# A change to a kernel

A Trainium2 kernel in Tile for eight cores. Each change is traced through the code before it is run; then its result is given, and at the end why.

## The inputs

From the reference program:

~~~python
kernel_name = 'mk_sandwich_d1_jaxref_r4_185ccd'
_drawn_inputs = setup_float32
def setup_float32(seed: int=0):
    np.random.seed(seed)
    _w = jnp.asarray
    def _L0_attn_setup():
        import jax, jax.numpy as jnp
        import numpy as np
        EMBED = 1024
        HEADS = 16
        HEAD_DIM = EMBED // HEADS
        ROT = 64
        B, S = (1, 512)
        MASK_VAL = -1000000000.0
        def _rotate_every_two(x):
            r = jnp.stack((x[..., 1::2], x[..., ::2]), axis=-1)
            return r.reshape(x.shape)
        def _fixed_pos_embedding(seq_len, rot_dim):
            inv_freq = 1.0 / 10000.0 ** (jnp.arange(0, rot_dim, 2, dtype=jnp.float32) / rot_dim)
            t = jnp.arange(seq_len, dtype=jnp.float32)
            sinusoid = jnp.einsum('i,j->ij', t, inv_freq)
            return (jnp.sin(sinusoid), jnp.cos(sinusoid))
        def _apply_rotary(x, sin, cos):
            sin = jnp.repeat(sin[None, :, None, :], 2, axis=3)
            cos = jnp.repeat(cos[None, :, None, :], 2, axis=3)
            return x * cos + _rotate_every_two(x) * sin
        key = jax.random.key(0)
        ks = jax.random.split(key, 5)
        sc = 0.02
        return {'hidden_states': jax.random.normal(ks[0], (B, S, EMBED), jnp.float32), 'Wq': jax.random.normal(ks[1], (EMBED, EMBED), jnp.float32) * sc, 'Wk': jax.random.normal(ks[2], (EMBED, EMBED), jnp.float32) * sc, 'Wv': jax.random.normal(ks[3], (EMBED, EMBED), jnp.float32) * sc, 'Wo': jax.random.normal(ks[4], (EMBED, EMBED), jnp.float32) * sc}
    _L0_attn_in = _L0_attn_setup()
    def _L0_ffn_setup():
        import jax, jax.numpy as jnp
        import numpy as np
        ALPHA = 32
        R = 16
        SCALING = ALPHA / R
        key = jax.random.key(0)
        k1, k2, k3, k4 = jax.random.split(key, 4)
        B_, S, D = (4, 512, 1024)
        H, r, O = (8, R, 1024)
        x = jax.random.normal(k1, (B_, S, D), dtype=jnp.float32)
        A = jax.random.normal(k2, (H, r, D), dtype=jnp.float32) * 0.02
        Bm = jax.random.normal(k3, (H, O, r), dtype=jnp.float32) * 0.02
        Wr = jax.random.normal(k4, (H, D), dtype=jnp.float32) * 0.02
        br = jnp.zeros((H,), dtype=jnp.float32)
        return {'x': x, 'A': A, 'B': Bm, 'Wr': Wr, 'br': br}
    _L0_ffn_in = _L0_ffn_setup()
    _d = {'L0_attn_hidden_states': _L0_attn_in['hidden_states'], 'L0_attn_Wq': _L0_attn_in['Wq'], 'L0_attn_Wk': _L0_attn_in['Wk'], 'L0_attn_Wv': _L0_attn_in['Wv'], 'L0_attn_Wo': _L0_attn_in['Wo'], 'L0_ffn_A': _L0_ffn_in['A'], 'L0_ffn_B': _L0_ffn_in['B'], 'L0_ffn_Wr': _L0_ffn_in['Wr'], 'L0_ffn_br': _L0_ffn_in['br']}
    _x0 = _d['L0_attn_hidden_states']
    _d['L0_attn_hidden_states'] = jax.random.normal(jax.random.fold_in(jax.random.key(0), 1), (4, 512, 1024), dtype=_x0.dtype)
    del _x0
    return _d
def setup_float32(seed=0):
    import zlib
    import numpy as np
    out = dict(_drawn_inputs(seed))
    spreads = {'L0_ffn_br': (0.0, 0.1)}
    factors = {}
    for name, (base, spread) in spreads.items():
        noise = np.random.default_rng([zlib.crc32(name.encode()), seed]).standard_normal(out[name].shape)
        drawn = base * np.exp(spread * noise) if base else spread * noise
        out[name] = jnp.asarray(drawn.astype(out[name].dtype))
    for name, factor in factors.items():
        out[name] = (out[name] * factor).astype(out[name].dtype)
    return out
def setup_inputs():
    return {k: jnp.asarray(v).astype(jnp.bfloat16) for k, v in setup_float32(0).items()}
~~~

## The kernel

This version passes the check below.

~~~python
import numpy as np
import ml_dtypes
from concourse import bass, mybir
from concourse.libnrt import (
    PhysicalAddress,
    get_dma_mask_from_physical,
    logical_to_physical_core_id,
)
ACT = mybir.ActivationFunctionType
OP = mybir.AluOpType
AX = mybir.AxisListType
ET = mybir.EngineType
BF = mybir.dt.bfloat16
F32 = mybir.dt.float32
EPS = 1e-5
NEG = -1.0e30
def input_shard_spec():
    return {
        "L0_attn_hidden_states": (("core_a", "core_b"), None, None),
        "L0_attn_Wq": (None, "hbm"),
        "L0_attn_Wk": (None, "hbm"),
        "L0_attn_Wv": (None, "hbm"),
    }
def _rope_table():
    inv = (1.0 / 10000.0 ** (np.arange(0, 64, 2, dtype=np.float32) / 64)).astype(np.float32)
    ang = np.arange(512, dtype=np.float32)[:, None] * inv[None, :]
    s, c = np.sin(ang), np.cos(ang)
    tab = np.zeros((128, 512), np.float32)
    for p in range(128):
        i = (p % 64) // 2
        tab[p] = (c[:, i] + s[:, i]) if p % 2 == 0 else (c[:, i] - s[:, i])
    return 0.25 * tab
def _consts():
    eye = np.eye(128, dtype=np.float32)
    basis = np.zeros((128, 128), np.float32)
    for i in range(0, 128, 2):
        basis[i, i] = basis[i, i + 1] = basis[i + 1, i] = 1.0
        basis[i + 1, i + 1] = -1.0
    r = np.arange(64)
    half = np.where(r[None, :] <= r[:, None], 0.0, NEG)
    lhs0, lhs1 = np.zeros((64, 128)), np.zeros((64, 128))
    lhs0[r, r] = 1.0
    lhs1[r[:63], 64 + r[:63]] = 1.0
    lhs1[63, 0:64] = 1.0
    rhs1 = half.copy()
    rhs1[63] = NEG
    low = np.tile(np.concatenate([lhs0, lhs1, half, rhs1], axis=1), (2, 1))
    return np.concatenate([eye, basis, low], axis=1).astype(ml_dtypes.bfloat16)
def _perm():
    eye = np.eye(128, dtype=np.float32)
    return np.concatenate([eye, np.roll(eye, 64, axis=1)], axis=0).astype(ml_dtypes.bfloat16)
def _pair():
    q = np.arange(128)
    same = np.where(q[:, None] % 64 == q[None, :] % 64, 1.0, 0.0)
    return np.stack([same / 2, np.eye(128) - same / 2, same / 1024], axis=1).astype(np.float32)
def _route(arm, rank):
    ph = logical_to_physical_core_id(arm.logical - arm.logical % 8 + rank, arm.node_id_4)
    return dict(
        pid=PhysicalAddress.from_phys(ph).pnc,
        routing_id=arm.pa.rid,
        dma_engine_mask=get_dma_mask_from_physical(arm.pa.phys, ph),
    )
def _engines(arm, src, dst):
    base = arm.logical - arm.logical % 8
    ps = logical_to_physical_core_id(base + src, arm.node_id_4)
    pd = logical_to_physical_core_id(base + dst, arm.node_id_4)
    return bin(get_dma_mask_from_physical(ps, pd)).count("1")
def kernel(tc, ins, outs):
    nc = tc.nc
    out = outs[0].ap().flatten_outer_dims()
    consts_d = nc.inline_tensor(_consts())
    rope_d = nc.inline_tensor(_rope_table())
    perm_d = nc.inline_tensor(_perm())
    pair_d = nc.inline_tensor(_pair())
    drams = dict(consts=consts_d, rope=rope_d, perm=perm_d, pair=pair_d)
    with (
        tc.sbuf_pool(name="w", bufs=1) as w,
        tc.sbuf_pool(name="wk", bufs=2) as wk,
        tc.sbuf_pool(name="sm", bufs=4) as sm,
        tc.psum_pool(name="ps", bufs=1) as ps,
    ):
        arecv = [w.tile([128, 4, 64], BF, name=f"arecv{t}") for t in range(4)]
        recv = [w.tile([128, 8, 512], BF, name=f"recv{t}") for t in range(4)]
        with tc.collective(
            replica_groups=[list(range(8))],
            shared_outs=[t[:] for t in arecv + recv],
            sems=8,
        ) as cc:
            _Kernel(tc, nc, ins, out, drams, w, wk, sm, ps, arecv, recv, cc).order()
class _Kernel:
    def __init__(self, tc, nc, ins, out, drams, w, wk, sm, ps, arecv, recv, cc):
        self.tc, self.nc, self.ins, self.out, self.d = tc, nc, ins, out, drams
        self.w, self.wk, self.sm, self.ps = w, wk, sm, ps
        self.arecv, self.recv, self.cc = arecv, recv, cc
    def load(self):
        nc, w, ins = self.nc, self.w, self.ins
        x = ins["L0_attn_hidden_states"]
        pid = nc.sync.partition_id()
        h = pid % 2
        self.xt = xt = w.tile([128, 4, 1024], BF, name="xt")
        self.cst = cst = w.tile([128, 5, 128], BF, name="cst")
        self.wv = w.tile([128, 8, 512], BF, name="wv")
        self.wkk = w.tile([128, 8, 512], BF, name="wkk")
        self.wq = w.tile([128, 8, 512], BF, name="wq")
        self.wo = w.tile([128, 8, 1024], BF, name="wo")
        self.rope = w.tile([128, 512], F32, name="rope")
        self.perm = w.tile([128, 128], BF, name="perm")
        self.pair = w.tile([128, 3, 128], F32, name="pair")
        self.xo = w.tile([128, 4, 512], BF, name="xo")
        self.bn = w.tile([128, 8, 128], BF, name="bn")
        self.an = w.tile([128, 1024], BF, name="an")
        self.wrn = w.tile([8, 1024], BF, name="wrn")
        self.brb = w.tile([128, 8], BF, name="brb")
        nc.scalar.preload_act_table_set("natural_log_exp_and_others")
        for t in range(2):
            nc.sync.dma_start(out=xt[:, t, :], in_=x[0, t * 128:(t + 1) * 128, :])
        nc.scalar.dma_start(out=cst[:], in_=self.d["consts"][:, :].rearrange("p (a c) -> p a c", a=5))
        v = ins["L0_attn_Wv"][:, :].rearrange("(k p) c -> p k c", p=128)
        for g in range(2):
            nc.sync.dma_start(out=self.wv[:, g * 4:(g + 1) * 4, :], in_=v[:, g * 4:(g + 1) * 4, :])
        for g in range(2):
            for tile, name in ((self.wkk, "L0_attn_Wk"), (self.wq, "L0_attn_Wq")):
                v = ins[name][:, :].rearrange("(k p) c -> p k c", p=128)
                nc.sync.dma_start(out=tile[:, :, g * 256:(g + 1) * 256], in_=v[:, :, g * 256:(g + 1) * 256])
            if g == 0:
                nc.sync.dma_start(out=self.rope[:], in_=self.d["rope"][:, :])
                for t in range(2, 4):
                    nc.sync.dma_start(out=xt[:, t, :], in_=x[0, t * 128:(t + 1) * 128, :])
        nc.sync.dma_start(out=self.an[:], in_=ins["L0_ffn_A"][:, :, :].rearrange("h r d -> (h r) d"))
        nc.sync.dma_start(out=self.wrn[:], in_=ins["L0_ffn_Wr"][:, :])
        nc.sync.dma_start(out=self.bn[:], in_=ins["L0_ffn_B"][:, :, :].rearrange("h (p i) r -> p h (i r)", p=128))
        nc.sync.dma_start(out=self.brb[:], in_=ins["L0_ffn_br"][:].unsqueeze(0).to_broadcast([128, 8]))
        nc.sync.dma_start(out=self.perm[:], in_=self.d["perm"][bass.ds(h * 128, 128), :])
        wod = ins["L0_attn_Wo"]
        for g in range(2):
            row = h * 512 if g == 0 else 512 - h * 512
            nc.sync.dma_start(
                out=self.wo[:, g * 4:(g + 1) * 4, :],
                in_=wod[bass.ds(row, 512), :].rearrange("(k p) c -> p k c", p=128),
            )
        nc.sync.dma_start(out=self.pair[:], in_=self.d["pair"][:, :, :])
        for t in range(4):
            for g in range(2):
                nc.sync.dma_start(out=self.xo[g * 64:(g + 1) * 64, t, :],
                                  in_=x[0, bass.ds(h * 64 + t * 128, 64), g * 512:(g + 1) * 512])
        self.ident, self.basis = cst[:, 0, :], cst[:, 1, :]
        self.eps = w.tile([128, 1], F32, name="eps")
        nc.gpsimd.memset(self.eps[:], EPS)
        self.vt = w.tile([128, 4, 512], BF, name="vt")
        self.xnT = w.tile([128, 8, 512], BF, name="xnT")
        self.kqT = w.tile([128, 4, 2, 512], BF, name="kqT")
    def bank(self, tag, shape, dt=F32, bufs=1):
        return self.ps.tile(shape, dt, name=tag, bufs=bufs)
    def wide(self, shape):
        self.turn += 1
        return self.bank("kq" if self.turn > 8 else ("kq", "y", "pp")[self.turn % 3], shape)
    def tr(self, shape):
        return self.ps.tile(shape, BF, name="tr")
    def rsqrt(self, v, eps=None):
        nc = self.nc
        lg = self.sm.tile([128, 1], F32, name="lg")
        nc.scalar.activation(lg[:], v, ACT.Ln, bias=self.eps[:] if eps is None else eps)
        rs = self.sm.tile([128, 1], F32, name="rs")
        nc.scalar.activation(rs[:], lg[:], ACT.Exp, scale=-0.5)
        return rs[:]
    def ln_stats(self, t):
        nc, sm, xt = self.nc, self.sm, self.xt
        st = sm.tile([128, 2, 6], F32, name="st")
        for g in range(2):
            nc.vector.bn_stats(st[:, g, :], xt[:, t, g * 512:(g + 1) * 512])
        mv = sm.tile([128, 2], F32, name="mv")
        nc.vector.bn_aggr(mv[:], st[:])
        r = self.rsqrt(mv[:, 1:2])
        xn = self.xn[t] = self.wk.tile([128, 1024], BF, name="xn", bufs=4)
        nc.vector.tensor_scalar(xn[:], xt[:, t, :], mv[:, 0:1], r, op0=OP.subtract, op1=OP.mult)
    def ln_flip(self, t):
        nc, xn = self.nc, self.xn[t]
        tr = self.bank("av" if t % 2 else "tr", [128, 8, 128], BF)
        for c in range(8):
            nc.tensor.transpose(tr[:, c, :], xn[:, c * 128:(c + 1) * 128], self.ident)
        nc.vector.tensor_copy(self.xnT[:, :, t * 128:(t + 1) * 128], tr[:])
    def vproj(self, t):
        nc = self.nc
        p = self.wide([128, 512])
        for c in range(8):
            nc.tensor.matmul(p[:], self.xnT[:, c, t * 128:(t + 1) * 128], self.wv[:, c, :], start=c == 0, stop=c == 7)
        nc.scalar.copy(self.vt[:, t, :], p[:])
    def kq_mm(self, j, u):
        nc = self.nc
        p = self.wide([128, 2, 256])
        for i, wt in enumerate((self.wkk, self.wq)):
            for c in range(8):
                nc.tensor.matmul(p[:, i, :], wt[:, c, j * 128:(j + 1) * 128], self.xnT[:, c, u * 256:(u + 1) * 256],
                                 start=c == 0, stop=c == 7)
        raw = self.wk.tile([128, 2, 256], BF, name="kqraw")
        nc.scalar.copy(raw[:], p[:])
        self.kqp[j, u] = p, raw
    def kq_rot(self, j, u):
        nc = self.nc
        p, raw = self.kqp.pop((j, u))
        nc.tensor.matmul(p[:].rearrange("p a b -> p (a b)"), self.basis, raw[:].rearrange("p a b -> p (a b)"),
                         start=True, stop=True)
        nc.vector.tensor_tensor(self.kqT[:, j, :, u * 256:(u + 1) * 256], p[:],
                                self.rope[:, u * 256:(u + 1) * 256].unsqueeze(1).to_broadcast([128, 2, 256]),
                                op=OP.mult)
    def scores(self, t, j):
        nc, kqT = self.nc, self.kqT
        if j == 0:
            self.ssum[t] = self.w.tile([128, 8], F32, name=f"ssum{t}")
        nk = 128 * (t + 1)
        s = [self.bank("s", [128, 512], bufs=3) for _ in range(2)]
        for e in range(2):
            r = slice(64 * e, 64 * e + 64)
            nc.tensor.matmul(s[e][:, 0:nk], kqT[r, j, 1, t * 128:(t + 1) * 128], kqT[r, j, 0, 0:nk],
                             start=True, stop=False, skip_group_check=True)
        for half in range(2):
            for e in range(2):
                r = slice(64 * e, 64 * e + 64)
                c0 = nk - 128 + 64 * half
                nc.tensor.matmul(s[e][:, c0:c0 + 64], self.cst[r, 2 + half, :],
                                 self.cst[r, 4, half * 64:(half + 1) * 64], start=False, stop=True,
                                 skip_group_check=True)
        p = self.wk.tile([128, 2, 512], BF, name="p", bufs=3)
        for e in range(2):
            nm = self.sm.tile([128, 1], F32, name="nm")
            nc.vector.tensor_reduce(nm[:], s[e][:, 0:nk], axis=AX.X, op=OP.max, negate=True)
            nc.scalar.activation(p[:, e, 0:nk], s[e][:, 0:nk], ACT.Exp, bias=nm[:],
                                 accum_out=self.ssum[t][:, 2 * j + e:2 * j + e + 1])
        self.probs[t, j] = p
    def flip(self, t, j):
        nc = self.nc
        p = self.probs.pop((t, j))
        tr = self.tr([128, 2, 4, 128])
        for e in range(2):
            for k in range(t + 1):
                nc.tensor.transpose(tr[:, e, k, :], p[:, e, k * 128:(k + 1) * 128], self.ident)
        pT = self.wk.tile([128, 2, 4, 128], BF, name="pT", bufs=3)
        if t > 1 and j % 2:
            nc.scalar.copy(pT[:, :, 0:t + 1, :], tr[:, :, 0:t + 1, :])
        else:
            nc.vector.tensor_copy(pT[:, :, 0:t + 1, :], tr[:, :, 0:t + 1, :])
        self.flips[t, j] = pT
    def values(self, t, j):
        nc = self.nc
        if j == 0:
            self.otok[t] = self.w.tile([128, 8, 64], BF, name=f"otok{t}")
        av = self.bank("av", [128, 2, 64])
        pT = self.flips.pop((t, j))
        for e in range(2):
            hd = 2 * j + e
            for k in range(t + 1):
                nc.tensor.matmul(av[:, e, :], pT[:, e, k, :], self.vt[:, k, hd * 64:(hd + 1) * 64],
                                 start=k == 0, stop=k == t, skip_group_check=True)
        rec = self.sm.tile([128, 2, 1], F32, name="rec")
        nc.vector.reciprocal(rec[:, :, 0], self.ssum[t][:, 2 * j:2 * j + 2])
        nc.vector.tensor_tensor(self.otok[t][:, 2 * j:2 * j + 2, :], av[:], rec[:].to_broadcast([128, 2, 64]),
                                op=OP.mult)
    def attn_close(self, t):
        nc, w = self.nc, self.w
        otok = self.otok[t]
        ot = otok[:].rearrange("p h d -> p (h d)")
        p = self.ps.tile([128, 4, 128], F32, name="tr")
        for c in range(4):
            nc.tensor.matmul(p[:, c, :], ot[:, c * 128:(c + 1) * 128], self.perm[:], start=True, stop=True,
                             skip_group_check=True)
        asend = w.tile([128, 4, 64], BF, name=f"asend{t}")
        aown = w.tile([128, 4, 64], BF, name=f"aown{t}")
        nc.vector.tensor_copy(asend[:], p[:, :, 64:128])
        nc.scalar.copy(aown[:], p[:, :, 0:64])
        return asend, aown
    def row_means(self):
        nc, w = self.nc, self.w
        self.amu = []
        for n, src in ((128, self.an), (8, self.wrn)):
            part = w.tile([n, 512], F32, name=f"apart{n}")
            nc.gpsimd.tensor_tensor(part[:], src[:, 0:512], src[:, 512:1024], op=OP.add)
            m = 256
            while m:
                nc.gpsimd.tensor_tensor(part[:, 0:m], part[:, 0:m], part[:, m:2 * m], op=OP.add)
                m //= 2
            self.amu.append(part[:, 0:1])
        self.bp = w.tile([128, 8, 8, 16], BF, name="bp")
        nc.gpsimd.tensor_copy(self.bp[:], self.bn[:].rearrange("p h (i r) -> p i h r", i=8))
    def prepare(self):
        nc, w = self.nc, self.w
        self.aw = aw = w.tile([128, 8, 136], BF, name="aw")
        self.bm = bm = w.tile([128, 1024], BF, name="bm")
        bp = self.bp
        for n, src, total in ((128, self.an, self.amu[0]), (8, self.wrn, self.amu[1])):
            mu = w.tile([n, 1], F32, name=f"amu{n}")
            nc.vector.tensor_scalar(mu[:], total, 1.0 / 1024.0, None, op0=OP.mult)
            nc.vector.tensor_scalar(src[:], src[:], mu[:], None, op0=OP.subtract)
        yield
        for n, src, col in ((128, self.an, 0), (8, self.wrn, 128)):
            tr = self.tr([128, 8, n])
            for c in range(8):
                nc.tensor.transpose(tr[:, c, :], src[:, c * 128:(c + 1) * 128], self.ident[0:n, 0:n])
            nc.vector.tensor_copy(aw[:, :, col:col + n], tr[:])
            yield
        mv = w.tile([128, 4, 2], F32, name="xomv")
        for t in range(4):
            st = self.sm.tile([128, 1, 6], F32, name="sto")
            nc.vector.bn_stats(st[:, 0, :], self.xo[:, t, :])
            nc.vector.bn_aggr(mv[:, t, :], st[:])
        yield
        p = self.bank("pp", [128, 8])
        nc.tensor.matmul(p[:], self.pair[:, 0, :], mv[:].rearrange("p a b -> p (a b)"), start=True, stop=True)
        self.mx = w.tile([128, 8], F32, name="mx")
        nc.vector.tensor_copy(self.mx[:], p[:])
        tr = self.tr([128, 8, 128])
        for i in range(8):
            nc.tensor.transpose(tr[:, i, :], bp[:, i, :, :].rearrange("p h r -> p (h r)"), self.ident)
        bsum = w.tile([128, 1], F32, name="bsum")
        braw = w.tile([128, 8, 128], BF, name="braw")
        nc.scalar.activation(braw[:], tr[:], ACT.Copy, accum_out=bsum[:])
        bmu = w.tile([128, 1], F32, name="bmu")
        nc.vector.tensor_scalar(bmu[:], bsum[:], 1.0 / 1024.0, None, op0=OP.mult)
        nc.vector.tensor_scalar(bm[:].rearrange("q (p i) -> q i p", i=8), braw[:], bmu[:], None, op0=OP.subtract)
        yield
        yield
        tr = self.tr([128, 8, 128])
        for c in range(8):
            nc.tensor.transpose(tr[:, c, :], bm[:, c * 128:(c + 1) * 128], self.ident)
        bT = w.tile([128, 8, 128], BF, name="bT")
        nc.vector.tensor_copy(bT[:], tr[:])
        yield
        g = self.bank("pp", [128, 128])
        for c in range(8):
            nc.tensor.matmul(g[:], bT[:, c, :], bT[:, c, :], start=c == 0, stop=c == 7)
        self.gram = w.tile([128, 2, 128], BF, name="gram")
        nc.vector.tensor_scalar(self.gram[:, 0, :], g[:], 1.0 / 1024.0, None, op0=OP.mult)
        nc.vector.scalar_tensor_tensor(self.gram[:, 1, :], g[:], 1.0 / 1024.0, self.gram[:, 0, :], op0=OP.mult,
                                       op1=OP.subtract)
    def post(self, t, aown):
        nc, sm, wk = self.nc, self.sm, self.wk
        yt, pt = (("y", "pp"), ("y", "pp"), ("kq", "s"), ("s", "s"))[t]
        nb = 3 if yt == "s" else 1
        y = self.bank(yt, [128, 512], bufs=nb)[:]
        pp = self.bank(pt, [128, 512], bufs=3 if pt == "s" else 1)[:]
        for c in range(8):
            src = aown if c < 4 else self.arecv[t]
            for g in range(2):
                nc.tensor.matmul(y[g * 64:(g + 1) * 64, :], src[:, c % 4, :], self.wo[:, c, g * 512:(g + 1) * 512],
                                 start=c == 0, stop=c == 7, skip_group_check=True)
        yield
        st = sm.tile([128, 1, 6], F32, name="sto")
        nc.vector.bn_stats(st[:, 0, :], y)
        mv = sm.tile([128, 2], F32, name="mv")
        nc.vector.bn_aggr(mv[:], st[:])
        nc.tensor.matmul(pp[:, 0:2], self.pair[:, 0, :], mv[:], start=True, stop=True, skip_group_check=True)
        nc.tensor.matmul(pp[:, 2:3], self.pair[:, 1, :], mv[:, 0:1], start=True, stop=True, skip_group_check=True)
        yield
        md = sm.tile([128, 3], F32, name="md")
        nc.vector.tensor_copy(md[:], pp[:, 0:3])
        v1 = sm.tile([128, 1], F32, name="v1")
        nc.vector.scalar_tensor_tensor(v1[:], md[:, 2:3], md[:, 2:3], md[:, 1:2], op0=OP.mult, op1=OP.add)
        r1 = self.rsqrt(v1[:])
        x1 = wk.tile([128, 512], BF, name="x1")
        nc.vector.scalar_tensor_tensor(x1[:], y, r1, self.xo[:, t, :], op0=OP.mult, op1=OP.add)
        m1 = sm.tile([128, 1], F32, name="m1")
        nc.vector.scalar_tensor_tensor(m1[:], md[:, 0:1], r1, self.mx[:, 2 * t:2 * t + 1], op0=OP.mult, op1=OP.add)
        tr = self.bank(yt, [128, 4, 128], BF, nb)
        for c in range(4):
            nc.tensor.transpose(tr[:, c, :], x1[:, c * 128:(c + 1) * 128], self.ident)
        x1T = wk.tile([128, 4, 128], BF, name="x1T")
        nc.vector.tensor_copy(x1T[:], tr[:])
        yield
        sq = sm.tile([128, 1], F32, name="sq")
        junk = wk.tile([128, 512], BF, name="junk2")
        nc.scalar.activation(junk[:], x1[:], ACT.Square, scale=-1.0, bias=m1[:], accum_out=sq[:])
        nc.tensor.matmul(pp[:, 4:5], self.pair[:, 2, :], sq[:], start=True, stop=True, skip_group_check=True)
        r2 = self.rsqrt(pp[:, 4:5])
        w2 = sm.tile([128, 1], F32, name="w2")
        nc.vector.tensor_scalar(w2[:], pp[:, 4:5], EPS, EPS / 256.0, op0=OP.add, op1=OP.mult)
        xc = wk.tile([128, 512], BF, name="xc")
        nc.vector.tensor_scalar(xc[:], x1[:], m1[:], self.mx[:, 2 * t:2 * t + 1], op0=OP.subtract, op1=OP.add)
        lw = pp[:, 8:144]
        for c in range(8):
            for dup in range(2):
                nc.tensor.matmul(lw[dup * 64:(dup + 1) * 64, :], x1T[:, c % 4, (c // 4) * 64:(c // 4 + 1) * 64],
                                 self.aw[:, c, :], start=c == 0, stop=c == 7, skip_group_check=True)
        z = sm.tile([128, 8], F32, name="z")
        nc.vector.scalar_tensor_tensor(z[:], lw[:, 128:136], r2, self.brb[:], op0=OP.mult, op1=OP.add)
        nz = sm.tile([128, 1], F32, name="nz")
        nc.vector.tensor_reduce(nz[:], z[:], axis=AX.X, op=OP.max, negate=True)
        ez = sm.tile([128, 8, 1], F32, name="ez")
        sz = sm.tile([128, 1], F32, name="sz")
        nc.scalar.activation(ez[:, :, 0], z[:], ACT.Exp, bias=nz[:], accum_out=sz[:])
        lo = wk.tile([128, 8, 16], BF, name="lo")
        nc.vector.tensor_tensor(lo[:], lw[:, 0:128].rearrange("p (h r) -> p h r", h=8),
                                ez[:].to_broadcast([128, 8, 16]), op=OP.mult)
        lof = lo[:].rearrange("p h r -> p (h r)")
        e3 = sm.tile([128, 1], F32, name="e3")
        nc.gpsimd.tensor_scalar(e3[:], sz[:], sz[:], w2[:], op0=OP.mult, op1=OP.mult)
        yield
        trl = self.bank(yt, [128, 128], BF, nb)
        nc.tensor.transpose(trl[:], lof, self.ident)
        loT = wk.tile([128, 128], BF, name="loT")
        nc.vector.tensor_copy(loT[:], trl[:])
        yield
        u = pp[:, 144:272]
        for i in range(2):
            nc.tensor.matmul(u, loT[:], self.gram[:, i, :], start=i == 0, stop=i == 1, skip_group_check=True)
        f = self.bank(yt, [128, 512], bufs=nb)[:]
        for g in range(2):
            nc.tensor.matmul(f[g * 64:(g + 1) * 64, :], loT[:, g * 64:(g + 1) * 64], self.bm[:, g * 512:(g + 1) * 512],
                             start=True, stop=True, skip_group_check=True)
        junk = wk.tile([128, 128], F32, name="junk3")
        q = sm.tile([128, 1], F32, name="q")
        nc.vector.tensor_tensor_reduce(junk[:], u, lof, 1.0, 0.0, OP.mult, OP.add, q[:])
        r3 = self.rsqrt(q[:], e3[:])
        nc.vector.scalar_tensor_tensor(self.recv[t][:, 0, :], f, r3, xc[:], op0=OP.mult, op1=OP.add)
    def exchange(self, xt=None, asend=None, gts=()):
        nc, cc = self.nc, self.cc
        outv = self.out.rearrange("(b t h k) c -> t k b h c", b=4, t=4, h=2)
        for arm in self.tc.SwitchCoreId([ET.Pool, ET.SP, ET.Activation] if gts else [ET.Pool]):
            r = arm.logical % 8
            if asend is not None:
                cc.remote_dma(self.arecv[xt][:], asend[:], remote_sem=cc.sems[xt], **_route(arm, r ^ 1))
                cc.wait_inc(cc.sems[xt], _engines(arm, r ^ 1, r), acquire=[self.arecv[xt][:]])
            for gt in gts:
                rv = self.recv[gt]
                if r:
                    cc.remote_dma(rv[:, r, :], rv[:, 0, :], remote_sem=cc.sems[4 + gt], **_route(arm, 0))
                    continue
                cc.wait_inc(cc.sems[4 + gt], sum(_engines(arm, q, 0) for q in range(1, 8)), acquire=[rv[:, 1:8, :]])
                for n in range(4):
                    g, hh = n // 2, n % 2
                    eng = nc.scalar if g and gt == 3 else nc.sync
                    eng.dma_start(out=outv[gt, :, :, hh, g * 512:(g + 1) * 512],
                                  in_=rv[g * 64:(g + 1) * 64, hh::2, :])
    def warm(self, n, tag="tr"):
        if not n:
            return
        d = self.bank(tag, [128, 512], bufs=3 if tag == "s" else 1)
        for _ in range(n):
            self.nc.tensor.matmul(d[:], self.dummy[:, 0:128], self.dummy[:], start=True, stop=True,
                                  skip_group_check=True)
    def order(self):
        self.kqp, self.probs, self.flips, self.ssum, self.otok, self.alive, self.posts = {}, {}, {}, {}, {}, [], []
        self.turn, self.xn = 0, {}
        self.dummy = self.w.tile([128, 512], BF, name="dummy")
        self.nc.vector.memset(self.dummy[:], 0.0)
        self.load()
        with self.tc.manual_schedule(engines={ET.PE, ET.Activation}):
            self.first()
        self.rest()
    def first(self):
        self.warm(11, "s")
        for t in range(2):
            self.ln_stats(t)
        self.ln_flip(0)
        self.warm(3, "s")
        self.ln_flip(1)
        for t in range(2):
            self.vproj(t)
        self.kq_mm(0, 0)
        for t in range(2, 4):
            self.ln_stats(t)
        self.kq_mm(1, 0)
        self.kq_rot(0, 0)
        self.kq_mm(2, 0)
        self.kq_rot(1, 0)
        self.row_means()
        for n in range(7):
            self.step(n)
    def advance(self):
        for g in list(self.posts):
            if next(g, self) is self:
                self.posts.remove(g)
    def rest(self):
        for n in range(7, 19):
            self.step(n)
        with self.tc.manual_schedule(engines={ET.PE}):
            while len(self.posts) > 1:
                self.advance()
                self.warm(1)
            self.exchange(gts=[2])
            while self.posts:
                self.advance()
                self.warm(2)
        self.exchange(gts=[3])
    def fill(self, n):
        if n in (1, 2):
            self.ln_flip(n + 1)
            if n == 1:
                self.kq_rot(3, 0)
            self.vproj(n + 1)
        kq = {0: (3, 0), 3: (0, 1), 5: (1, 1), 7: (2, 1), 9: (3, 1)}.get(n)
        if kq:
            self.kq_mm(*kq)
        rot = {0: (2, 0), 4: (0, 1), 6: (1, 1), 8: (2, 1), 10: (3, 1)}.get(n)
        if rot:
            self.kq_rot(*rot)
        if n == 4:
            self.posts.append(self.prepare())
        for _ in range(1 if n < 5 or n > 14 else 2):
            self.advance()
    def step(self, n):
        its = [(0, 0), (0, 1), (0, 2), (0, 3), (1, 0), (1, 1), (1, 2), (1, 3), (2, 0), (2, 1), (3, 0), (2, 2), (2, 3),
               (3, 1), (3, 2), (3, 3)]
        if n < 16:
            self.scores(*its[n])
        if 2 <= n < 18:
            self.flip(*its[n - 2])
        self.fill(n)
        if n >= 3:
            t, j = its[n - 3]
            self.values(t, j)
            if j == 3:
                asend, aown = self.attn_close(t)
                self.exchange(t, asend, [t - 2] if t >= 2 else [])
                self.alive.append((t, aown))
        if self.alive and (not self.posts or self.alive[0][0] >= 2):
            self.posts.append(self.post(*self.alive.pop(0)))
~~~

## The check

Each version is built for the chip and then run in the instruction-level simulator with its race detector on. The run must end, and the outputs must be finite and agree with the reference within bounds. A version can fail by a data race, a semaphore race, a deadlock, NaN or inf, wrong values, a read of memory that it has not written, or a refusal by the build. The simulator fills memory that was never written with NaN and refuses most reads of bytes that still belong to an earlier tile. Tile gives a tile its slot at its first write; tiles of one tag take their slots in the order in which the code first writes them, while other ready work may be reordered; a deadlock over slots is found when the kernel is built.

## Change 1, to the kernel above

~~~diff
--- before.py
+++ after.py
@@ -52,7 +52,7 @@
 def _pair():
     q = np.arange(128)
     same = np.where(q[:, None] % 64 == q[None, :] % 64, 1.0, 0.0)
-    return np.stack([same / 2, np.eye(128) - same / 2, same / 1024], axis=1).astype(np.float32)
+    return np.stack([same / 2, same / 1024], axis=1).astype(np.float32)
 def _route(arm, rank):
     ph = logical_to_physical_core_id(arm.logical - arm.logical % 8 + rank, arm.node_id_4)
     return dict(
@@ -105,7 +105,7 @@
         self.wo = w.tile([128, 8, 1024], BF, name="wo")
         self.rope = w.tile([128, 512], F32, name="rope")
         self.perm = w.tile([128, 128], BF, name="perm")
-        self.pair = w.tile([128, 3, 128], F32, name="pair")
+        self.pair = w.tile([128, 2, 128], F32, name="pair")
         self.xo = w.tile([128, 4, 512], BF, name="xo")
         self.bn = w.tile([128, 8, 128], BF, name="bn")
         self.an = w.tile([128, 1024], BF, name="an")
@@ -259,7 +259,7 @@
         nc, w = self.nc, self.w
         otok = self.otok[t]
         ot = otok[:].rearrange("p h d -> p (h d)")
-        p = self.ps.tile([128, 4, 128], F32, name="tr")
+        p = self.bank(("y", "kq", "y", "tr")[t], [128, 4, 128])
         for c in range(4):
             nc.tensor.matmul(p[:, c, :], ot[:, c * 128:(c + 1) * 128], self.perm[:], start=True, stop=True,
                              skip_group_check=True)
@@ -268,61 +268,79 @@
         nc.vector.tensor_copy(asend[:], p[:, :, 64:128])
         nc.scalar.copy(aown[:], p[:, :, 0:64])
         return asend, aown
-    def row_means(self):
+    def row_sums(self):
         nc, w = self.nc, self.w
-        self.amu = []
-        for n, src in ((128, self.an), (8, self.wrn)):
-            part = w.tile([n, 512], F32, name=f"apart{n}")
-            nc.gpsimd.tensor_tensor(part[:], src[:, 0:512], src[:, 512:1024], op=OP.add)
+        self.wsum = w.tile([128, 8, 1], F32, name="wsum")
+        self.asum = w.tile([128, 1, 1], F32, name="asum")
+        self.rsum = w.tile([8, 1, 1], F32, name="rsum")
+        for n, r, src, dst in ((128, 1, self.an[:].unsqueeze(1), self.asum[:]),
+                               (8, 1, self.wrn[:].unsqueeze(1), self.rsum[:]),
+                               (128, 4, self.wo[:, 4:8, :], self.wsum[:, 4:8, :])):
+            part = self.wk.tile([n, r, 512], F32, name=f"part{n}{r}", bufs=1)
+            nc.gpsimd.tensor_tensor(part[:], src[:, :, 0:512], src[:, :, 512:1024], op=OP.add)
             m = 256
             while m:
-                nc.gpsimd.tensor_tensor(part[:, 0:m], part[:, 0:m], part[:, m:2 * m], op=OP.add)
+                nc.gpsimd.tensor_tensor(dst if m == 1 else part[:, :, 0:m], part[:, :, 0:m], part[:, :, m:2 * m],
+                                        op=OP.add)
                 m //= 2
-            self.amu.append(part[:, 0:1])
-        self.bp = w.tile([128, 8, 8, 16], BF, name="bp")
-        nc.gpsimd.tensor_copy(self.bp[:], self.bn[:].rearrange("p h (i r) -> p i h r", i=8))
+            if n == 8:
+                self.bp = w.tile([128, 8, 8, 16], BF, name="bp")
+                nc.gpsimd.tensor_copy(self.bp[:], self.bn[:].rearrange("p h (i r) -> p i h r", i=8))
+    def wo_sum(self, c):
+        junk = self.wk.tile([128, 1024], BF, name="junk")
+        self.nc.scalar.activation(junk[:], self.wo[:, c, :], ACT.Copy, accum_out=self.wsum[:, c, :])
+    def center(self, n, src, total):
+        nc = self.nc
+        mu = self.w.tile([n, 1], F32, name=f"amu{n}")
+        nc.vector.tensor_scalar(mu[:], total, 1.0 / 1024.0, None, op0=OP.mult)
+        nc.vector.tensor_scalar(src[:], src[:], mu[:], None, op0=OP.subtract)
     def prepare(self):
         nc, w = self.nc, self.w
         self.aw = aw = w.tile([128, 8, 136], BF, name="aw")
         self.bm = bm = w.tile([128, 1024], BF, name="bm")
-        bp = self.bp
-        for n, src, total in ((128, self.an, self.amu[0]), (8, self.wrn, self.amu[1])):
-            mu = w.tile([n, 1], F32, name=f"amu{n}")
-            nc.vector.tensor_scalar(mu[:], total, 1.0 / 1024.0, None, op0=OP.mult)
-            nc.vector.tensor_scalar(src[:], src[:], mu[:], None, op0=OP.subtract)
-        yield
-        for n, src, col in ((128, self.an, 0), (8, self.wrn, 128)):
-            tr = self.tr([128, 8, n])
-            for c in range(8):
-                nc.tensor.transpose(tr[:, c, :], src[:, c * 128:(c + 1) * 128], self.ident[0:n, 0:n])
-            nc.vector.tensor_copy(aw[:, :, col:col + n], tr[:])
-            yield
         mv = w.tile([128, 4, 2], F32, name="xomv")
-        for t in range(4):
+        def stats(t):
             st = self.sm.tile([128, 1, 6], F32, name="sto")
             nc.vector.bn_stats(st[:, 0, :], self.xo[:, t, :])
             nc.vector.bn_aggr(mv[:, t, :], st[:])
-        yield
-        p = self.bank("pp", [128, 8])
-        nc.tensor.matmul(p[:], self.pair[:, 0, :], mv[:].rearrange("p a b -> p (a b)"), start=True, stop=True)
-        self.mx = w.tile([128, 8], F32, name="mx")
-        nc.vector.tensor_copy(self.mx[:], p[:])
-        tr = self.tr([128, 8, 128])
+        self.center(128, self.an, self.asum[:, 0, :])
+        yield
+        tr = self.bank("y", [128, 8, 128], BF)
+        for c in range(8):
+            nc.tensor.transpose(tr[:, c, :], self.an[:, c * 128:(c + 1) * 128], self.ident)
+        nc.vector.tensor_copy(aw[:, :, 0:128], tr[:])
+        self.wo_sum(0)
+        yield
+        self.center(8, self.wrn, self.rsum[:, 0, :])
+        tr = self.bank("pp", [128, 8, 128], BF)
         for i in range(8):
-            nc.tensor.transpose(tr[:, i, :], bp[:, i, :, :].rearrange("p h r -> p (h r)"), self.ident)
+            nc.tensor.transpose(tr[:, i, :], self.bp[:, i, :, :].rearrange("p h r -> p (h r)"), self.ident)
         bsum = w.tile([128, 1], F32, name="bsum")
         braw = w.tile([128, 8, 128], BF, name="braw")
         nc.scalar.activation(braw[:], tr[:], ACT.Copy, accum_out=bsum[:])
+        stats(0)
+        yield
+        tr = self.bank("y", [128, 8, 8], BF)
+        for c in range(8):
+            nc.tensor.transpose(tr[:, c, :], self.wrn[:, c * 128:(c + 1) * 128], self.ident[0:8, 0:8])
+        nc.vector.tensor_copy(aw[:, :, 128:136], tr[:])
+        self.wo_sum(1)
+        yield
         bmu = w.tile([128, 1], F32, name="bmu")
         nc.vector.tensor_scalar(bmu[:], bsum[:], 1.0 / 1024.0, None, op0=OP.mult)
         nc.vector.tensor_scalar(bm[:].rearrange("q (p i) -> q i p", i=8), braw[:], bmu[:], None, op0=OP.subtract)
         yield
-        yield
-        tr = self.tr([128, 8, 128])
+        self.wo_sum(2)
+        stats(1)
+        yield
+        tr = self.bank("y", [128, 8, 128], BF)
         for c in range(8):
             nc.tensor.transpose(tr[:, c, :], bm[:, c * 128:(c + 1) * 128], self.ident)
         bT = w.tile([128, 8, 128], BF, name="bT")
         nc.vector.tensor_copy(bT[:], tr[:])
+        yield
+        self.wo_sum(3)
+        stats(2)
         yield
         g = self.bank("pp", [128, 128])
         for c in range(8):
@@ -331,54 +349,69 @@
         nc.vector.tensor_scalar(self.gram[:, 0, :], g[:], 1.0 / 1024.0, None, op0=OP.mult)
         nc.vector.scalar_tensor_tensor(self.gram[:, 1, :], g[:], 1.0 / 1024.0, self.gram[:, 0, :], op0=OP.mult,
                                        op1=OP.subtract)
+        stats(3)
+        yield
+        self.wb = w.tile([128, 8, 2], BF, name="wb")
+        nc.vector.tensor_scalar(self.wb[:, :, 0:1], self.wsum[:], -1.0 / 1024.0, None, op0=OP.mult)
+        nc.vector.scalar_tensor_tensor(self.wb[:, :, 1:2], self.wsum[:], -1.0 / 1024.0, self.wb[:, :, 0:1],
+                                       op0=OP.mult, op1=OP.subtract)
+        p = self.bank("pp", [128, 8])
+        nc.tensor.matmul(p[:], self.pair[:, 0, :], mv[:].rearrange("p a b -> p (a b)"), start=True, stop=True)
+        self.nmx = w.tile([128, 8], F32, name="nmx")
+        nc.vector.tensor_scalar(self.nmx[:], p[:], -1.0, None, op0=OP.mult)
     def post(self, t, aown):
         nc, sm, wk = self.nc, self.sm, self.wk
-        yt, pt = (("y", "pp"), ("y", "pp"), ("kq", "s"), ("s", "s"))[t]
+        yt, pt = (("y", "pp"), ("kq", "pp"), ("y", "s"), ("s", "s"))[t]
         nb = 3 if yt == "s" else 1
         y = self.bank(yt, [128, 512], bufs=nb)[:]
-        pp = self.bank(pt, [128, 512], bufs=3 if pt == "s" else 1)[:]
-        for c in range(8):
-            src = aown if c < 4 else self.arecv[t]
+        for c in range(8):
+            if c == 4:
+                yield
+                yield
+                pp = self.bank(pt, [128, 512], bufs=3 if pt == "s" else 1)[:]
+                for k in range(8):
+                    for g in range(2):
+                        nc.tensor.matmul(pp[g * 64:(g + 1) * 64, 0:2], (aown if k < 4 else self.arecv[t])[:, k % 4, :],
+                                         self.wb[:, k, :], start=k == 0, stop=k == 7, skip_group_check=True)
             for g in range(2):
-                nc.tensor.matmul(y[g * 64:(g + 1) * 64, :], src[:, c % 4, :], self.wo[:, c, g * 512:(g + 1) * 512],
-                                 start=c == 0, stop=c == 7, skip_group_check=True)
-        yield
-        st = sm.tile([128, 1, 6], F32, name="sto")
-        nc.vector.bn_stats(st[:, 0, :], y)
-        mv = sm.tile([128, 2], F32, name="mv")
-        nc.vector.bn_aggr(mv[:], st[:])
-        nc.tensor.matmul(pp[:, 0:2], self.pair[:, 0, :], mv[:], start=True, stop=True, skip_group_check=True)
-        nc.tensor.matmul(pp[:, 2:3], self.pair[:, 1, :], mv[:, 0:1], start=True, stop=True, skip_group_check=True)
-        yield
-        md = sm.tile([128, 3], F32, name="md")
-        nc.vector.tensor_copy(md[:], pp[:, 0:3])
-        v1 = sm.tile([128, 1], F32, name="v1")
-        nc.vector.scalar_tensor_tensor(v1[:], md[:, 2:3], md[:, 2:3], md[:, 1:2], op0=OP.mult, op1=OP.add)
-        r1 = self.rsqrt(v1[:])
+                nc.tensor.matmul(y[g * 64:(g + 1) * 64, :], (aown if c < 4 else self.arecv[t])[:, c % 4, :],
+                                 self.wo[:, c, g * 512:(g + 1) * 512], start=c == 0, stop=c == 7,
+                                 skip_group_check=True)
+        nmy = sm.tile([128, 1], F32, name="nmy")
+        nc.vector.tensor_reduce(nmy[:], pp[:, 0:2], axis=AX.X, op=OP.add)
+        yield
+        sq = sm.tile([128, 1], F32, name="sq")
+        junk = wk.tile([128, 512], BF, name="junk2")
+        nc.scalar.activation(junk[:], y, ACT.Square, bias=nmy[:], accum_out=sq[:])
+        yield
+        nc.tensor.matmul(pp[:, 4:5], self.pair[:, 1, :], sq[:], start=True, stop=True, skip_group_check=True)
+        r1 = self.rsqrt(pp[:, 4:5])
+        yield
         x1 = wk.tile([128, 512], BF, name="x1")
         nc.vector.scalar_tensor_tensor(x1[:], y, r1, self.xo[:, t, :], op0=OP.mult, op1=OP.add)
         m1 = sm.tile([128, 1], F32, name="m1")
-        nc.vector.scalar_tensor_tensor(m1[:], md[:, 0:1], r1, self.mx[:, 2 * t:2 * t + 1], op0=OP.mult, op1=OP.add)
+        nc.vector.scalar_tensor_tensor(m1[:], nmy[:], r1, self.nmx[:, 2 * t:2 * t + 1], op0=OP.mult, op1=OP.add)
+        yield
         tr = self.bank(yt, [128, 4, 128], BF, nb)
         for c in range(4):
             nc.tensor.transpose(tr[:, c, :], x1[:, c * 128:(c + 1) * 128], self.ident)
+        sq = sm.tile([128, 1], F32, name="sq")
+        junk = wk.tile([128, 512], BF, name="junk2")
+        nc.scalar.activation(junk[:], x1[:], ACT.Square, bias=m1[:], accum_out=sq[:])
         x1T = wk.tile([128, 4, 128], BF, name="x1T")
         nc.vector.tensor_copy(x1T[:], tr[:])
         yield
-        sq = sm.tile([128, 1], F32, name="sq")
-        junk = wk.tile([128, 512], BF, name="junk2")
-        nc.scalar.activation(junk[:], x1[:], ACT.Square, scale=-1.0, bias=m1[:], accum_out=sq[:])
-        nc.tensor.matmul(pp[:, 4:5], self.pair[:, 2, :], sq[:], start=True, stop=True, skip_group_check=True)
-        r2 = self.rsqrt(pp[:, 4:5])
-        w2 = sm.tile([128, 1], F32, name="w2")
-        nc.vector.tensor_scalar(w2[:], pp[:, 4:5], EPS, EPS / 256.0, op0=OP.add, op1=OP.mult)
         xc = wk.tile([128, 512], BF, name="xc")
-        nc.vector.tensor_scalar(xc[:], x1[:], m1[:], self.mx[:, 2 * t:2 * t + 1], op0=OP.subtract, op1=OP.add)
+        nc.vector.tensor_scalar(xc[:], x1[:], m1[:], self.nmx[:, 2 * t:2 * t + 1], op0=OP.add, op1=OP.subtract)
+        yield
+        nc.tensor.matmul(pp[:, 6:7], self.pair[:, 1, :], sq[:], start=True, stop=True, skip_group_check=True)
+        r2 = self.rsqrt(pp[:, 6:7])
         lw = pp[:, 8:144]
         for c in range(8):
             for dup in range(2):
                 nc.tensor.matmul(lw[dup * 64:(dup + 1) * 64, :], x1T[:, c % 4, (c // 4) * 64:(c // 4 + 1) * 64],
                                  self.aw[:, c, :], start=c == 0, stop=c == 7, skip_group_check=True)
+        yield
         z = sm.tile([128, 8], F32, name="z")
         nc.vector.scalar_tensor_tensor(z[:], lw[:, 128:136], r2, self.brb[:], op0=OP.mult, op1=OP.add)
         nz = sm.tile([128, 1], F32, name="nz")
@@ -386,6 +419,9 @@
         ez = sm.tile([128, 8, 1], F32, name="ez")
         sz = sm.tile([128, 1], F32, name="sz")
         nc.scalar.activation(ez[:, :, 0], z[:], ACT.Exp, bias=nz[:], accum_out=sz[:])
+        w2 = sm.tile([128, 1], F32, name="w2")
+        nc.vector.tensor_scalar(w2[:], pp[:, 6:7], EPS, EPS / 256.0, op0=OP.add, op1=OP.mult)
+        yield
         lo = wk.tile([128, 8, 16], BF, name="lo")
         nc.vector.tensor_tensor(lo[:], lw[:, 0:128].rearrange("p (h r) -> p h r", h=8),
                                 ez[:].to_broadcast([128, 8, 16]), op=OP.mult)
@@ -409,11 +445,12 @@
         q = sm.tile([128, 1], F32, name="q")
         nc.vector.tensor_tensor_reduce(junk[:], u, lof, 1.0, 0.0, OP.mult, OP.add, q[:])
         r3 = self.rsqrt(q[:], e3[:])
+        yield
         nc.vector.scalar_tensor_tensor(self.recv[t][:, 0, :], f, r3, xc[:], op0=OP.mult, op1=OP.add)
     def exchange(self, xt=None, asend=None, gts=()):
         nc, cc = self.nc, self.cc
         outv = self.out.rearrange("(b t h k) c -> t k b h c", b=4, t=4, h=2)
-        for arm in self.tc.SwitchCoreId([ET.Pool, ET.SP, ET.Activation] if gts else [ET.Pool]):
+        for arm in self.tc.SwitchCoreId([ET.Pool] + ([ET.SP] if gts else []) + ([ET.Activation] if 3 in gts else [])):
             r = arm.logical % 8
             if asend is not None:
                 cc.remote_dma(self.arecv[xt][:], asend[:], remote_sem=cc.sems[xt], **_route(arm, r ^ 1))
@@ -437,14 +474,17 @@
             self.nc.tensor.matmul(d[:], self.dummy[:, 0:128], self.dummy[:], start=True, stop=True,
                                   skip_group_check=True)
     def order(self):
-        self.kqp, self.probs, self.flips, self.ssum, self.otok, self.alive, self.posts = {}, {}, {}, {}, {}, [], []
+        self.kqp, self.probs, self.flips, self.ssum, self.otok, self.aown, self.posts = {}, {}, {}, {}, {}, {}, []
+        self.closing = None
         self.turn, self.xn = 0, {}
         self.dummy = self.w.tile([128, 512], BF, name="dummy")
         self.nc.vector.memset(self.dummy[:], 0.0)
         self.load()
-        with self.tc.manual_schedule(engines={ET.PE, ET.Activation}):
+        with self.tc.manual_schedule(engines={ET.PE, ET.Activation, ET.DVE}):
             self.first()
-        self.rest()
+            for n in range(19):
+                self.step(n)
+            self.tail()
     def first(self):
         self.warm(11, "s")
         for t in range(2):
@@ -461,24 +501,20 @@
         self.kq_rot(0, 0)
         self.kq_mm(2, 0)
         self.kq_rot(1, 0)
-        self.row_means()
-        for n in range(7):
-            self.step(n)
+        self.row_sums()
     def advance(self):
         for g in list(self.posts):
             if next(g, self) is self:
                 self.posts.remove(g)
-    def rest(self):
-        for n in range(7, 19):
-            self.step(n)
-        with self.tc.manual_schedule(engines={ET.PE}):
-            while len(self.posts) > 1:
-                self.advance()
-                self.warm(1)
-            self.exchange(gts=[2])
-            while self.posts:
-                self.advance()
-                self.warm(2)
+    def tail(self):
+        self.exchange(gts=[1])
+        while len(self.posts) > 1:
+            self.advance()
+            self.warm(1)
+        self.exchange(gts=[2])
+        while self.posts:
+            self.advance()
+            self.warm(1)
         self.exchange(gts=[3])
     def fill(self, n):
         if n in (1, 2):
@@ -486,30 +522,38 @@
             if n == 1:
                 self.kq_rot(3, 0)
             self.vproj(n + 1)
-        kq = {0: (3, 0), 3: (0, 1), 5: (1, 1), 7: (2, 1), 9: (3, 1)}.get(n)
+        rot = {0: (2, 0), 4: (0, 1), 5: (1, 1), 6: (2, 1), 8: (3, 1)}.get(n)
+        if rot:
+            self.kq_rot(*rot)
+        kq = {0: (3, 0), 3: (0, 1), 4: (1, 1), 5: (2, 1), 7: (3, 1)}.get(n)
         if kq:
             self.kq_mm(*kq)
-        rot = {0: (2, 0), 4: (0, 1), 6: (1, 1), 8: (2, 1), 10: (3, 1)}.get(n)
-        if rot:
-            self.kq_rot(*rot)
-        if n == 4:
+        if n == 3:
             self.posts.append(self.prepare())
-        for _ in range(1 if n < 5 or n > 14 else 2):
-            self.advance()
     def step(self, n):
         its = [(0, 0), (0, 1), (0, 2), (0, 3), (1, 0), (1, 1), (1, 2), (1, 3), (2, 0), (2, 1), (3, 0), (2, 2), (2, 3),
                (3, 1), (3, 2), (3, 3)]
         if n < 16:
             self.scores(*its[n])
+        if self.closing is not None:
+            self.close(self.closing)
+            self.closing = None
+        start = {7: 0, 12: 1, 17: 2}.get(n)
+        if start is not None:
+            self.posts.append(self.post(start, self.aown[start]))
         if 2 <= n < 18:
             self.flip(*its[n - 2])
         self.fill(n)
+        self.advance()
         if n >= 3:
             t, j = its[n - 3]
             self.values(t, j)
             if j == 3:
-                asend, aown = self.attn_close(t)
-                self.exchange(t, asend, [t - 2] if t >= 2 else [])
-                self.alive.append((t, aown))
-        if self.alive and (not self.posts or self.alive[0][0] >= 2):
-            self.posts.append(self.post(*self.alive.pop(0)))
+                self.closing = t
+        if n == 18:
+            self.close(3)
+            self.posts.append(self.post(3, self.aown[3]))
+        self.advance()
+    def close(self, t):
+        asend, self.aown[t] = self.attn_close(t)
+        self.exchange(t, asend, [0] if t == 2 else [])
~~~

### Trace

1. The hunks in order.
 - `_pair` drops its middle matrix, and the `pair` tile becomes [128, 2, 128].
 - `attn_close` takes its bank from `("y", "kq", "y", "tr")[t]`.
 - `row_means` becomes `row_sums`, adding `asum`, `rsum`, `wsum` and wk tags `part1281`, `part81`, `part1284`. `wo_sum` and `center` are new.
 - `prepare` is re-cut over banks "y" and "pp" and adds `wb` and `nmx`.
 - `post` gets new tags, takes the mean from `wb`, the variance from a Square, and has 13 yields.
 - `exchange` switches Activation only if 3 is in `gts`.
 - `order` puts PE, Activation and DVE in one manual schedule. `tail`, `fill`, `step` and `close` set a new order.

2. Does `pair` still match its uses? Index 0 is same/2 and index 1 is same/1024. The uses are `self.pair[:, 0, :]` for `nmx`, and `self.pair[:, 1, :]` for both square sums. No index 2 remains. The DMA source is [128, 2, 128], equal to the tile.

3. Who writes `wsum` before `wb` reads it? Pool writes rows 4 to 7: at m == 1 the output is `dst`, [128, 4, 1], from `part[:, :, 0:1]` and `part[:, :, 1:2]`. `wo_sum(0..3)` writes rows 0 to 3 by `accum_out=self.wsum[:, c, :]`, at prepare segments 2, 4, 6 and 8. `wb` is built in segment 10. All eight columns are written, in SBUF, so Pool's operands are legal. `asum` and `rsum` come the same way before `center`, which subtracts in place; Tile's dependency tracking holds that write behind Pool's reads.

4. Is the mean right? `wb[:, :, 0]` is the bf16 of -wsum/1024 and `wb[:, :, 1]` its residue. The matmul over k = 0..7 gives both 64-row halves of `pp[:, 0:2]` the token's value, and `nmy` adds the columns to -mean(y). `wsum` is taken from the same `wo` tile, so the rank-dependent row order agrees. The Square with bias `nmy` sums (y - mean)^2 over 512 columns; same/1024 joins the halves, giving the variance over 1024.

5. Do the signs close? `m1` = nmy·r1 + nmx is minus the old m1. The Square now adds it where the old one used scale -1. `xc` = (x1 + m1) - nmx equals x1 - old m1 + mx. The values agree with the old algebra.

6. Accumulation bits in `pp`. The 0:2 groups start once for each half, in different quadrants, and finish before `pp[:, 4:5]` starts. Then come 6:7, lw and u, each finished before the next start. The `y` group stays open across two yields. The PSUM page of the Trainium skill limits a first-matmul clear to its own bank and quadrants, and `y` holds its bank alone meanwhile. No partial sum loses its bits.

7. Now the slots. With PE, Activation and DVE in program order, a one-buffer tag whose next tile is written before the old tile's last read can deadlock. For `wide`, turns 1 to 8 give y, pp, kq, y, pp, kq, y, pp, then kq.
 - In `first`, `kq_mm(1,0)` takes y before `kq_rot(0,0)` ends kq. `kq_mm(2,0)` takes pp, and then rot(1,0) ends y.
 - In step 0, rot(2,0) ends pp and `kq_mm(3,0)` takes kq.
 - In step 1, rot(3,0) ends kq and vproj(2) takes y.
 - In step 2, vproj(3) takes pp.
 - In steps 3, 4, 5 and 7 the kq matmuls follow the rotation that frees kq, since `fill` now rotates first: (0,1) at 4, (1,1) at 5, (2,1) at 6, (3,1) at 8.

 No tile is overtaken.

8. Prepare's ten segments run at 3a, 3b, 4a, 4b, 5a, 5b, 6a, 6b, 7a, 7b. Bank y is used at 3b, 4b and 6a, with its copy in the same segment. Bank pp is used at 4a, 7a and 7b, also read in the same segment. `close(0)` takes y at the head of step 7, after 6a. Post 0 then takes y at 7a and pp at 8a, after 7b.

9. The posts have 14 segments A to N.
 - Post 0: A at 7a, C at 8a, x1 (last read of y) at F 9b, the y transposes at G 10a, u at M 13a, f's last read at N 13b.
 - Post 1: starts in step 12 on kq; `close(1)` used kq in step 11. Its C at 13a takes pp. `list(self.posts)` runs post 0 first, so M's `tensor_tensor_reduce` on u precedes it.
 - `close(2)` takes y in step 16, after 13b; post 2 takes y at 17a.
 - Post 1 ends at 18b.

 These tags close.

10. Tag "s" with three slots: scores end in step 15. Post 2's pp takes one at 18a, post 3's y another at 18b, post 3's pp the third at tail advance 2. Could post 3's transposes at advance 6 find none? Post 3's y is last read at advance 5, so one slot is free, though post 2's older pp lives until advance 9. Tile allocates from a free pool, so that slot serves. A strict rotation would cycle here.

11. SBUF tags: probabilities live n-2, n-1, n in three slots; `pT` needs at most two. `xc` lives H to N: post 2 over advances 4 to 10 and post 3 from 7, two slots. `sq` has two tiles in a post, D to E and G to I, within four. `junk` is never read. Growth is about 12 KiB on a sum near 180 KiB, inside 208 KiB.

12. Do kqT and the values arrive? Scores (2,0) at step 8 need rot(0,1) from step 4; (2,3) at 12 needs rot(3,1) from 8; (3,1) at 13 needs rot(1,1). `aown[0]` is set in step 7 before `post(0)` is made, `aown[1]` at 11 and `aown[2]` at 16, each before its post.

13. Exchanges. `gts` runs [0] at `close(2)`, then [1], [2], [3] in `tail`, each once. Posts 0 and 1 end at 13b and 18b; post 2 ends at advance 10, which leaves the loop. Core 0 sends its `asend` in each arm before it waits for outputs, so no peer is starved. The scalar queue is used only for gt 3, where Activation is in the switch. An Activation switch inside a schedule that fixes Activation is new; the printed lines show no rule against it.

14. Bank conflicts: Activation reads `pp[:, 6:7]` in `rsqrt` while lw matmuls write that bank. Tile's bank-level dependencies serialise different engines on one bank, so the two are ordered.

15. Nothing found fails. The riskiest new access is post 3's "s" tile at advance 6, closed by x1's last read of `y` at advance 5 and allocation from the free pool. The residual risk is a slot cycle from the fixed DVE order. The forecast is a pass.

Verdict before the run: it passes the check (chance of passing: 82 in 100).

### Result

The version passed the check.

## Why change 1 passed

A near version deadlocked:

~~~text
concourse.bass_interp.DeadlockException: Deadlock detected!
Tile pp_3157 (needed by I-3158, InstMatmult from kernel.py::375) is waiting for a slot of tag 'pp' (without tag= or offset=, a tile's tag is its name) of pool 'ps' (bufs=1); all of that tag's slots are held by pp_1863.
If the tiles on a line above must be live at the same time, raise bufs= for their tag or give some of them another tag.
Core 0, ins I-3159, InstMatmult from kernel.py::375 deadlocked waiting for instruction I-3158, InstMatmult from kernel.py::375 to start in instruction I-3159
[cut]
~~~

From that version to this one (the hunks that bear on the fault; 2 others are left out):

~~~diff
--- before.py
+++ after.py
@@ -362,21 +362,20 @@
     def post(self, t, aown):
         nc, sm, wk = self.nc, self.sm, self.wk
-        yt, pt = (("y", "pp"), ("y", "pp"), ("kq", "s"), ("s", "s"))[t]
+        yt, pt = (("y", "pp"), ("kq", "pp"), ("y", "s"), ("s", "s"))[t]
         nb = 3 if yt == "s" else 1
         y = self.bank(yt, [128, 512], bufs=nb)[:]
-        pp = self.bank(pt, [128, 512], bufs=3 if pt == "s" else 1)[:]
         for c in range(8):
             if c == 4:
                 yield
                 yield
-            src = aown if c < 4 else self.arecv[t]
+                pp = self.bank(pt, [128, 512], bufs=3 if pt == "s" else 1)[:]
+                for k in range(8):
+                    for g in range(2):
+                        nc.tensor.matmul(pp[g * 64:(g + 1) * 64, 0:2], (aown if k < 4 else self.arecv[t])[:, k % 4, :],
+                                         self.wb[:, k, :], start=k == 0, stop=k == 7, skip_group_check=True)
             for g in range(2):
-                r = slice(g * 64, (g + 1) * 64)
-                nc.tensor.matmul(pp[r, 0:2], src[:, c % 4, :], self.wb[:, c, :], start=c == 0, stop=c == 7,
+                nc.tensor.matmul(y[g * 64:(g + 1) * 64, :], (aown if c < 4 else self.arecv[t])[:, c % 4, :],
+                                 self.wo[:, c, g * 512:(g + 1) * 512], start=c == 0, stop=c == 7,
                                  skip_group_check=True)
-            for g in range(2):
-                r = slice(g * 64, (g + 1) * 64)
-                nc.tensor.matmul(y[r, :], src[:, c % 4, :], self.wo[:, c, g * 512:(g + 1) * 512],
-                                 start=c == 0, stop=c == 7, skip_group_check=True)
         nmy = sm.tile([128, 1], F32, name="nmy")
         nc.vector.tensor_reduce(nmy[:], pp[:, 0:2], axis=AX.X, op=OP.add)
@@ -536,10 +536,10 @@
         if n < 16:
             self.scores(*its[n])
-        start = {8: 0, 13: 1, 17: 2}.get(n)
-        if start is not None:
-            self.posts.append(self.post(start, self.aown[start]))
         if self.closing is not None:
             self.close(self.closing)
             self.closing = None
+        start = {7: 0, 12: 1, 17: 2}.get(n)
+        if start is not None:
+            self.posts.append(self.post(start, self.aown[start]))
         if 2 <= n < 18:
             self.flip(*its[n - 2])
~~~

Three engines, PE, Activation and DVE, now run in program order, and tag "pp" has one slot (`bufs=1`). The place nearest to breaking is the hand-over of "pp" from post 0 to post 1. Post 0 last reads it through `u` in `nc.vector.tensor_tensor_reduce(junk[:], u, lof, ...)`.

With `start = {7: 0, 12: 1, 17: 2}` and two advances a step, post 0 makes that read in its thirteenth segment, the first advance of step 13. Post 1 takes `pp` only after the two yields at `if c == 4:`, in its third segment, in that same advance. `for g in list(self.posts):` runs post 0 first, so the read precedes the write by position alone.

The near version wrote `pp` in post 1's first segment, the first advance of step 13, while post 0, started at step 8, would read `u` only in step 14. The message says a matmul's `pp` tile waits while `pp_1863` holds the only slot. Post 0's tile is the likely holder: prepare's last one ends in step 7, and posts 2 and 3 do not use "pp".

The changed tag matters too: post 1's `y` moves to "kq", since post 0 keeps "y" until its last segment. The slot count comes from the message, the order from the code.

On a chip. No chip run of this version is shown, and a pass in the simulator leaves that open.

The trace in hindsight. The forecast was right. Step 9 decided it: it put post 0's read of `u` and post 1's first `pp` write in the same advance of step 13, in that order. The near version's message confirms that this order matters. Step 15 ranked the "s" slot as riskiest; the near run points to "pp" instead.



Step 10 rested on allocation from a free pool, and the pass settles that this use of "s" builds. Step 13 closed the Activation switch on the lack of a printed rule; the pass settles that it builds here. Its point that peers are not starved needs no send order, because `cc.wait_inc` by default executes nothing and holds no engine.

To carry over. When a change fixes the program order of the engines that fill and read a one-buffer PSUM tag, list for each interleaved generator the advance of its first write and last read, and check that each last read comes earlier in code than the next generator's first write.
